# A change to a kernel

A Trainium2 kernel in Tile for eight cores. Each change is traced through the code before it is run; then its result is given, and at the end why.

## The inputs

From the reference program:

~~~python
kernel_name = 'mk_seq_postln_d1_jaxref_r8_668b85'
~~~

The reference program's inputs, by name, type and shape, before any split over the cores:

~~~text
L0_attn_x: bfloat16 [1, 2048, 128]
L0_attn_q_proj_weight: bfloat16 [128, 128]
L0_attn_k_proj_weight: bfloat16 [128, 128]
L0_attn_v_proj_weight: bfloat16 [128, 128]
L0_attn_o_proj_weight: bfloat16 [128, 128]
L0_ffn_ln1_w: bfloat16 [128]
L0_ffn_ln1_b: bfloat16 [128]
L0_ffn_w_qkv: bfloat16 [128, 384]
L0_ffn_w_proj: bfloat16 [128, 128]
L0_ffn_ln2_w: bfloat16 [128]
L0_ffn_ln2_b: bfloat16 [128]
L0_ffn_gate_w: bfloat16 [128, 8]
L0_ffn_gate_b: bfloat16 [8]
L0_ffn_w1: bfloat16 [8, 128, 512]
L0_ffn_w2: bfloat16 [8, 512, 128]
~~~

## The kernel

This version passes the check below.

~~~python
import numpy as np
import ml_dtypes
from concourse import mybir
import concourse.bass as bass
AF = mybir.ActivationFunctionType
ALU = mybir.AluOpType
F32 = mybir.dt.float32
F16 = mybir.dt.float16
BF = mybir.dt.bfloat16
U32 = mybir.dt.uint32
G8 = [list(range(8))]
SCALE = float(1.0 / np.sqrt(8.0))
EPS = 1e-5
SHIFT2 = 40.0
def input_shard_spec():
    return {}
def _tables():
    inv = 1.0 / 10000.0 ** (np.arange(0, 8, 2, dtype=np.float32) / 8)
    ang = np.arange(2048, dtype=np.float32)[:, None] * inv.astype(np.float32)
    cos, sin = np.cos(ang), np.sin(ang)
    p = np.arange(128)
    d = p % 8
    C = cos[:, d // 2].T
    S = sin[:, d // 2].T * np.where(d % 2 == 0, -1.0, 1.0)[:, None]
    CS = np.stack([C, S], 1).reshape(128, 2, 16, 16, 8)
    CS = np.ascontiguousarray(CS.transpose(2, 0, 1, 4, 3)).reshape(4, 4, 128, 2, 128)
    CS = np.ascontiguousarray(CS.transpose(0, 2, 3, 1, 4)).reshape(4, 128, 2, 512).astype(np.float16)
    hm = (p[:, None] // 8 == np.arange(16)[None, :]).astype(np.float32)
    r, pp = p[:, None] // 16, p[:, None] % 16
    ii = np.arange(16)[None, :]
    dm = np.stack([np.where(8 * pp + r <= 8 * ii + c, 3e38, 0.0) for c in range(8)], 1)
    kk = np.arange(128)[None, :]
    cau = (128 * np.arange(8)[:, None] + 8 * (kk % 16) + kk // 16)[None] - 8 * p[:, None, None]
    ipm = np.zeros((128, 256), np.float32)
    ipm[p, p] = 1.0
    ipm[p, 128 + (p ^ 1)] = 1.0
    return CS, hm, dm.astype(ml_dtypes.bfloat16), ipm.astype(ml_dtypes.bfloat16), cau.astype(np.float16)
def kernel(tc, ins, outs):
    nc = tc.nc
    CS, hm, dm, ipm, cau = _tables()
    d_cs = nc.inline_tensor(CS, name="tab_cs")
    d_hm = nc.inline_tensor(hm, name="tab_hm")
    d_dm = nc.inline_tensor(np.ascontiguousarray(dm), name="tab_dm")
    d_id = nc.inline_tensor(np.eye(128, dtype=np.float32), name="tab_id")
    d_ip = nc.inline_tensor(ipm, name="tab_ip")
    d_cau = nc.inline_tensor(np.ascontiguousarray(cau), name="tab_cau")
    d_io = nc.inline_tensor(np.tile(np.arange(8, dtype=np.float32), (128, 1)), name="tab_iota")
    LO, HI = float(2.0 ** -120), float(2.0 ** 100)
    x = ins["L0_attn_x"]
    out = outs[0]
    with (
        tc.sbuf_pool(name="const", bufs=1) as cp,
        tc.sbuf_pool(name="pp", bufs=6) as ppool,
        tc.sbuf_pool(name="wk", bufs=2) as wk,
        tc.psum_pool(name="sc", bufs=2) as scp,
        tc.psum_pool(name="acc", bufs=1) as accp,
        tc.psum_pool(name="ms", bufs=2) as msp,
    ):
        head = tc.manual_schedule(engines={mybir.EngineType.PE, mybir.EngineType.Activation, mybir.EngineType.DVE})
        head.__enter__()
        pid = nc.vector.partition_id()
        xn = cp.tile([128, 2, 1024], BF, name="xn")
        xv = x[0].rearrange("(t p r) d -> p t (r d)", t=2, p=128, r=8)
        wq = cp.tile([128, 4, 128], BF, name="wq")
        ip = cp.tile([128, 256], BF, name="ip")
        idf = cp.tile([128, 128], F32, name="idf")
        cs = cp.tile([128, 2, 2048], F16, name="cs")
        hmt = cp.tile([128, 16], F32, name="hmt")
        dma = cp.tile([128, 8, 16], BF, name="dma")
        iot = cp.tile([128, 8], F32, name="iot")
        idb = ip[:, 0:128]
        def wld(eng, n, k):
            eng.dma_start(out=wq[:, n, :], in_=ins[f"L0_attn_{k}_proj_weight"][:, :])
        nc.sync.dma_start(out=xn[:, 0, :], in_=xv[:, 0, :])
        nc.scalar.dma_start(out=ip[:], in_=d_ip[:])
        wld(nc.sync, 1, "k")
        nc.scalar.dma_start(out=hmt[:], in_=d_hm[:])
        wld(nc.sync, 0, "q")
        nc.sync.dma_start(out=cs[:, :, 0:512], in_=d_cs[:][0])
        nc.sync.dma_start(out=cs[:, :, 512:1024], in_=d_cs[:][1])
        wld(nc.sync, 2, "v")
        nc.sync.dma_start(out=xn[:, 1, :], in_=xv[:, 1, :])
        nc.sync.dma_start(out=dma[:], in_=d_dm[:])
        nc.sync.dma_start(out=cs[:, :, 1024:1536], in_=d_cs[:][2])
        nc.sync.dma_start(out=cs[:, :, 1536:2048], in_=d_cs[:][3])
        wld(nc.sync, 3, "o")
        nc.sync.dma_start(out=idf[:], in_=d_id[:])
        wqkv = cp.tile([128, 384], BF, name="wqkv")
        nc.sync.dma_start(out=wqkv[:], in_=ins["L0_ffn_w_qkv"][:, :])
        wpr = cp.tile([128, 128], BF, name="wpr")
        nc.sync.dma_start(out=wpr[:], in_=ins["L0_ffn_w_proj"][:, :])
        lnb = cp.tile([128, 4], BF, name="lnb")
        for n, k in enumerate(("ln1_w", "ln1_b", "ln2_w", "ln2_b")):
            nc.sync.dma_start(out=lnb[:, n:n + 1], in_=ins[f"L0_ffn_{k}"][:].rearrange("(p o) -> p o", o=1))
        gwb = cp.tile([128, 8], BF, name="gwb")
        nc.sync.dma_start(out=gwb[:], in_=ins["L0_ffn_gate_w"][:, :])
        gbb = cp.tile([1, 8], BF, name="gbb")
        nc.sync.dma_start(out=gbb[:], in_=ins["L0_ffn_gate_b"][:].rearrange("(o e) -> o e", o=1))
        nc.sync.dma_start(out=iot[:], in_=d_io[:])
        w1 = cp.tile([128, 8, 512], BF, name="w1")
        nc.sync.dma_start(out=w1[:], in_=ins["L0_ffn_w1"][:, :, :].rearrange("e d h -> d e h"))
        w2 = cp.tile([128, 4, 8, 128], BF, name="w2")
        for c in range(4):
            nc.sync.dma_start(out=w2[:, c, :, :], in_=ins["L0_ffn_w2"][:, 128 * c:128 * c + 128, :].rearrange("e p d -> p e d"))
        mh = cp.tile([128, 2], F32, name="mh")
        nc.vector.memset(mh[:], -0.5)
        one1 = cp.tile([1, 128], F32, name="one1")
        nc.vector.memset(one1[:], 1.0)
        v1 = cp.tile([128, 16, 16, 9], F16, name="v1")
        nc.gpsimd.memset(v1[:, :, :, 8:9], 1.0)
        dP = [cp.tile([128, 16, 128], BF, name=f"dP{k}") for k in range(8)]
        for k in range(1, 8):
            nc.gpsimd.memset(dP[k][:, :, 0:16 * k], 0.0)
        pays = []
        for t in range(2):
            pay = cp.tile([128, 272], F16, name=f"pay{t}")
            nc.gpsimd.memset(pay[:, 128:272].rearrange("p (h e) -> p h e", e=9)[:, :, 8:9], 1.0)
            pays.append(pay)
        rxs = [cp.tile([128, 8, 272], F16, name=f"rx{t}") for t in range(2)]
        ros = [cp.tile([128, 8, 128], BF, name=f"ro{t}") for t in range(2)]
        recs = cp.tile([128, 4, 16], F32, name="recs")
        xT = cp.tile([128, 2, 8, 8, 16], BF, name="xT")
        xTf = xT[:].rearrange("p t k r q -> p (t k r q)")
        k1 = cp.tile([128, 2048], F16, name="k1")
        wT = cp.tile([128, 6, 128], BF, name="wT")
        qbd1 = cp.tile([128, 2, 16, 128], F16, name="qbd1")
        qbd2 = cp.tile([128, 2, 16, 128], F16, name="qbd2")
        hmx = cp.tile([128, 16, 128], F16, name="hmx")
        dmt = cp.tile([128, 16], BF, name="dmt")
        xoT = cp.tile([128, 2, 128], BF, name="xoT")
        WQ, WQS, WK, WKS, WV, WO = range(6)
        def tr_w(specs, cpy=None, pool=msp, tag="ms"):
            ps = pool.tile([128, 2, 128], BF, name="ps_w", tag=tag)
            for n, (src, sw, dst) in enumerate(specs):
                nc.tensor.transpose(ps[:, n, :], wq[:, src, :], ip[:, 128 * sw:128 * sw + 128])
            d0 = specs[0][2]
            (cpy or nc.vector.tensor_copy)(wT[:, d0:d0 + len(specs), :], ps[:, 0:len(specs), :])
        def half_x(t, hf, cpy):
            ps = msp.tile([128, 4, 128], BF, name="ps_x", tag="ms")
            for r in range(4):
                nc.tensor.transpose(ps[:, r, :], xn[:, t, 512 * hf + 128 * r:512 * hf + 128 * r + 128], idb)
            cpy(xT[:, t, :, 4 * hf:4 * hf + 4, :].rearrange("p k r q -> p r k q"), ps[:].rearrange("p r (k q) -> p r k q", q=16))
        def kmm(kb0, nb, pool, tag):
            n = 128 * nb
            ps = pool.tile([128, 2, 256], F32, name="ps_k", tag=tag)
            for w in range(2):
                nc.tensor.matmul(ps[:, w, 0:n], wT[:, (WK, WKS)[w], :], xTf[:, 128 * kb0:128 * kb0 + n], start=True, stop=True)
            return ps
        def kmul(kb0, nb, ps):
            n = 128 * nb
            t1 = wk.tile([128, 2, 256], F16, name="rt1", tag="rt1", bufs=3)
            nc.vector.tensor_tensor(t1[:, :, 0:n], ps[:, :, 0:n], cs[:, :, 128 * kb0:128 * kb0 + n], op=ALU.mult)
            return t1
        def kadd(kb0, nb, t1, eng):
            n = 128 * nb
            eng.tensor_tensor(k1[:, 128 * kb0:128 * kb0 + n], t1[:, 0, 0:n], t1[:, 1, 0:n], op=ALU.add)
        def kpart(kb0, nb, pool, tag, add=None):
            kadd(kb0, nb, kmul(kb0, nb, kmm(kb0, nb, pool, tag)), add or nc.vector)
        def chunk_v(ch, cpy=None):
            ps = msp.tile([128, 4, 128], F32, name="ps_v", tag="ms")
            for b in range(4):
                o = 512 * ch + 128 * b
                nc.tensor.matmul(ps[:, b, :], xTf[:, o:o + 128], wT[:, WV, :], start=True, stop=True)
            (cpy or nc.vector.tensor_copy)(v1[:, 4 * ch:4 * ch + 4, :, 0:8], ps[:].rearrange("p b (h e) -> p b h e", e=8))
        def bd(dst, src, h0=0, h1=16, eng=None):
            (eng or nc.vector).tensor_tensor(dst[:, h0:h1, :], hmx[:, h0:h1, :], src.unsqueeze(1).to_broadcast([128, h1 - h0, 128]), op=ALU.mult)
        def q_x(t):
            nc.vector.tensor_copy(xoT[:, t, :].rearrange("p (k q) -> p k q", q=16), xT[:, t, :, bass.ds(pid, 1), :].rearrange("p k o q -> p k (o q)"))
        def q_mm(t):
            ps = msp.tile([128, 2, 128], F32, name="ps_q", tag="ms")
            for w in range(2):
                nc.tensor.matmul(ps[:, w, :], wT[:, (WQ, WQS)[w], :], xoT[:, t, :], start=True, stop=True)
            return ps
        def q_mul(t, ps):
            tq = cs[:, :, 1024 * t:1024 * t + 1024].rearrange("p w (k r q) -> p w k r q", k=8, r=8)
            t1 = wk.tile([128, 2, 128], F16, name="qt", tag="qt")
            nc.vector.tensor_tensor(t1[:].rearrange("p w (k q) -> p w k q", q=16), ps[:].rearrange("p w (k q) -> p w k q", q=16), tq[:, :, :, bass.ds(pid, 1), :].rearrange("p w k o q -> p w k (o q)"), op=ALU.mult)
            return t1
        def q_add(t1):
            q1 = wk.tile([128, 128], F16, name="q1", tag="q1")
            nc.vector.tensor_tensor(q1[:], t1[:, 0, :], t1[:, 1, :], op=ALU.add)
            return q1
        pend = []
        def flush(k=0):
            while len(pend) > k:
                pend.pop(0)()
        LAG = 2
        def group(qbd, t, acc, subs, bias=0.0, nm=None):
            ps = scp.tile([128, 2, 512], F32, name="ps_s", tag="sc")
            off = 0
            pvs = []
            for kT, vfn, h0, nh, first, last, i0, diag in subs:
                n = 128 - i0
                hb = nh // 2
                w = hb * n
                for b in range(2):
                    o = ps[:, b, off:off + w]
                    hs = slice(h0 + b * hb, h0 + (b + 1) * hb)
                    if nm is not None:
                        nc.tensor.matmul(o, one16[:], nm[:, hs, i0:128], start=True, stop=False)
                    if nm is not None and diag:
                        nc.tensor.matmul(o, idb, dmn[:, 0:hb, 0:n], start=False, stop=False)
                    nc.tensor.matmul(o, kT, qbd[:, t, hs, i0:128], start=nm is None, stop=True)
                if diag:
                    P = dP[i0 // 16][:, h0:h0 + nh, :]
                else:
                    P = ppool.tile([128, 8, 128], BF, name="P", tag="P")
                pvs.append((P, off, w, subs[len(pvs)]))
                off += w
            for P, o, w, (kT, vfn, h0, nh, first, last, i0, diag) in pvs:
                hb = nh // 2
                nc.scalar.activation(P[:, 0:nh, i0:128].rearrange("p (b j) n -> p b j n", b=2), ps[:, :, o:o + w].rearrange("p b (j n) -> p b j n", j=hb), AF.Exp, scale=SCALE, bias=bias)
                if diag:
                    pv = P[:, 0:nh, i0:i0 + 16]
                    nc.vector.tensor_tensor(pv, pv, dmt[:].unsqueeze(1).to_broadcast([128, nh, 16]), op=ALU.min)
            def do_pv():
                for P, o, w, (kT, vfn, h0, nh, first, last, i0, diag) in pvs:
                    for j in range(nh):
                        nc.tensor.matmul(acc[:, h0 + j, :], P[:, j, :], vfn(h0 + j), start=first and h0 + j == 0, stop=last, skip_group_check=True)
            pend.append(do_pv)
            flush(LAG)
        def rstd(src, dst):
            nc.gpsimd.tensor_tensor(dst, src, mh[:, 0:src.shape[1]], op=ALU.pow)
        def ln_stats(y):
            st = wk.tile([128, 6], F32, name="st", tag="st")
            nc.vector.bn_stats(st[:], y)
            mv = wk.tile([128, 2], F32, name="mv", tag="mv")
            nc.vector.bn_aggr(mv[:], st[:])
            return mv
        x1s = [cp.tile([128, 128], F32, name=f"x1_{t}") for t in range(2)]
        def normalise(acc, ri):
            rec = recs[:, ri, :]
            nc.vector.reciprocal(rec, acc[:, :, 8])
            att = wk.tile([128, 16, 8], F16, name="att", tag="att")
            nc.vector.tensor_tensor(att[:], acc[:, :, 0:8], rec.unsqueeze(2).to_broadcast([128, 16, 8]), op=ALU.mult)
            return att
        idh = cp.tile([128, 128], F16, name="idh")
        nc.gpsimd.tensor_copy(idh[:], idb[:])
        lnf = cp.tile([128, 4], F32, name="lnf")
        gwf = cp.tile([128, 8], F32, name="gwf")
        gbf = cp.tile([1, 8], F32, name="gbf")
        def proj(att, w, res, name):
            ps = msp.tile([128, 128], F16, name="ps_at", tag="ms")
            nc.tensor.transpose(ps[:], att[:].rearrange("p h e -> p (h e)"), idh[:])
            aT = wk.tile([128, 128], F16, name="aT", tag="aT")
            nc.vector.tensor_copy(aT[:], ps[:])
            yield
            py = msp.tile([128, 128], F32, name="ps_y", tag="ms")
            nc.tensor.matmul(py[:], aT[:], w, start=True, stop=True)
            y = wk.tile([128, 128], F32, name=name, tag=name)
            nc.vector.tensor_tensor(y[:], py[:], res, op=ALU.add)
            yield
            return y
        def fin1(t, acc):
            att = normalise(acc, t)
            yield
            y = yield from proj(att, wT[:, WO, :], xn[:, t, bass.ds(pid * 128, 128)], "y1")
            mv = ln_stats(y[:])
            tt = wk.tile([128, 2], F32, name="tt", tag="tt")
            nc.vector.tensor_scalar(tt[:, 0:1], mv[:, 1:2], EPS, None, op0=ALU.add)
            rt = wk.tile([128, 1], F32, name="rt", tag="rt")
            nc.vector.reciprocal(rt[:], tt[:, 0:1])
            nc.vector.tensor_scalar(tt[:, 1:2], mv[:, 1:2], rt[:], EPS, op0=ALU.mult, op1=ALU.add)
            rr = wk.tile([128, 2], F32, name="rr", tag="rr")
            rstd(tt[:], rr[:])
            yield
            x1 = x1s[t]
            nc.vector.tensor_scalar(x1[:], y[:], mv[:, 0:1], rr[:, 0:1], op0=ALU.subtract, op1=ALU.mult)
            z = wk.tile([128, 128], F32, name="z", tag="z")
            nc.vector.tensor_scalar(z[:], x1[:], rr[:, 1:2], None, op0=ALU.mult)
            yield
            pz = msp.tile([128, 128], F32, name="ps_z", tag="ms")
            nc.tensor.transpose(pz[:], z[:], idf[:])
            xf = wk.tile([128, 128], F32, name="xf", tag="xf")
            nc.vector.tensor_scalar(xf[:], pz[:], lnf[:, 0:1], lnf[:, 1:2], op0=ALU.mult, op1=ALU.add)
            xh = wk.tile([128, 2, 128], F16, name="xh", tag="xh")
            nc.vector.tensor_copy(xh[:, 0, :], xf[:])
            nc.vector.tensor_tensor(xh[:, 1, :], xf[:], xh[:, 0, :], op=ALU.subtract)
            yield
            yield
            pay = pays[t]
            pk = msp.tile([128, 128], F32, name="ps_k2", tag="ms")
            for q in range(2):
                nc.tensor.matmul(pk[:], wqkv[:, 128:256], xh[:, q, :], start=q == 0, stop=q == 1)
            nc.vector.tensor_copy(pay[:, 0:128], pk[:])
            yield
            pv = msp.tile([128, 128], F32, name="ps_v2", tag="ms")
            for q in range(2):
                nc.tensor.matmul(pv[:], xh[:, q, :], wqkv[:, 256:384], start=q == 0, stop=q == 1)
            nc.vector.tensor_copy(pay[:, 128:272].rearrange("p (h e) -> p h e", e=9)[:, :, 0:8], pv[:].rearrange("p (h e) -> p h e", e=8))
            yield
            with tc.collective(replica_groups=G8, shared_outs=[rxs[t][:]], sems=1) as cc:
                (r,) = cc.sems
                cc.remote_dma_broadcast_einops(rxs[t][:], pay[:], remote_sem=r, repeat="R p f -> S p R f")
                cc.wait_inc(r, 16, acquire=[rxs[t][:]])
            pq = msp.tile([128, 128], F32, name="ps_q2", tag="ms")
            for q in range(2):
                nc.tensor.matmul(pq[:], wqkv[:, 0:128], xh[:, q, :], start=q == 0, stop=q == 1)
            q2 = wk.tile([128, 128], F16, name="q2", tag="q2")
            nc.vector.tensor_copy(q2[:], pq[:])
            yield
            bd(qbd2[:, t], q2[:], 0, 8)
            yield
            bd(qbd2[:, t], q2[:], 8, 16)
            yield
        bads = cp.tile([128, 2], F16, name="bads")
        rxb = cp.tile([128, 8, 2], F16, name="rxb")
        ones1 = cp.tile([128, 1], F16, name="ones1")
        nc.gpsimd.memset(ones1[:], 1.0)
        preok = cp.tile([128, 16], F32, name="preok")
        avg = cp.tile([128, 128], F32, name="avg")
        nc.gpsimd.memset(avg[:], 1.0 / 128.0)
        wgc = cp.tile([128, 8], F32, name="wgc")
        gB = cp.tile([128, 8], F32, name="gB")
        iou = cp.tile([128, 8], U32, name="iou")
        def in_range(dst, src, prev):
            nc.vector.scalar_tensor_tensor(dst, src, LO, prev, op0=ALU.is_ge, op1=ALU.mult)
            nc.vector.scalar_tensor_tensor(dst, src, HI, dst, op0=ALU.is_le, op1=ALU.mult)
        def flag_pre():
            nc.vector.memset(preok[:], 1.0)
            for ri in range(3):
                in_range(preok[:], recs[:, ri, :], preok[:])
        def flag_local():
            in_range(preok[:], recs[:, 3, :], preok[:])
            fm = wk.tile([128, 1], F32, name="fm", tag="fm")
            nc.vector.tensor_reduce(fm[:], preok[:], axis=mybir.AxisListType.X, op=ALU.min)
            nc.vector.tensor_scalar(bads[:], fm[:].to_broadcast([128, 2]), -1.0, 1.0, op0=ALU.mult, op1=ALU.add)
        def flag_send():
            with tc.collective(replica_groups=G8, shared_outs=[rxb[:]], sems=1) as cc:
                (r,) = cc.sems
                cc.remote_dma_broadcast_einops(rxb[:], bads[:], remote_sem=r, repeat="R p f -> S p R f")
                cc.wait_inc(r, 16, acquire=[rxb[:]])
        fi = cp.tile([1, 1], mybir.dt.int32, name="fi")
        def flag_value():
            pf = msp.tile([1, 16], F32, name="ps_f", tag="ms")
            nc.tensor.matmul(pf[:], ones1[:], rxb[:].rearrange("p r f -> p (r f)"), start=True, stop=True)
            fs = wk.tile([1, 1], F32, name="fs", tag="fs")
            nc.vector.tensor_reduce(fs[:], pf[:], axis=mybir.AxisListType.X, op=ALU.add)
            nc.vector.tensor_copy(fi[:], fs[:])
        def gate_consts():
            nc.vector.tensor_copy(iou[:], iot[:])
            wg = wk.tile([128, 8], F32, name="wg", tag="wg")
            nc.vector.tensor_scalar(wg[:], gwf[:], lnf[:, 2:3], None, op0=ALU.mult)
            yield
            yield
            pm = msp.tile([128, 2, 8], F32, name="ps_g", tag="ms")
            nc.tensor.matmul(pm[:, 0, :], avg[:], wg[:], start=True, stop=True)
            nc.tensor.matmul(pm[:, 1, :], one1[:], gbf[:], start=True, stop=False)
            nc.tensor.matmul(pm[:, 1, :], lnf[:, 3:4].to_broadcast([128, 128]), gwf[:], start=False, stop=True)
            nc.vector.tensor_tensor(wgc[:], wg[:], pm[:, 0, :], op=ALU.subtract)
            nc.vector.tensor_copy(gB[:], pm[:, 1, :])
            yield
        def rstd1(mv, name):
            r = wk.tile([128, 1], F32, name=name, tag=name)
            nc.vector.tensor_scalar(mv[:, 1:2], mv[:, 1:2], EPS, None, op0=ALU.add)
            nc.gpsimd.tensor_tensor(r[:], mv[:, 1:2], mh[:, 0:1], op=ALU.pow)
            return r
        def send_out(t, cur):
            mv = ln_stats(cur[:])
            rr = rstd1(mv, "rro")
            ob = wk.tile([128, 128], BF, name="ob", tag="ob")
            nc.vector.tensor_scalar(ob[:], cur[:], mv[:, 0:1], rr[:], op0=ALU.subtract, op1=ALU.mult)
            with tc.collective(replica_groups=G8, shared_outs=[ros[t][:]], sems=1) as cc:
                (r,) = cc.sems
                cc.remote_dma_broadcast_einops(ros[t][:], ob[:], remote_sem=r, repeat="R p f -> S p R f")
                cc.wait_inc(r, 16, acquire=[ros[t][:]])
            nc.sync.dma_start(out=out[0].rearrange("(t p r) d -> t p (r d)", t=2, p=128, r=8)[t], in_=ros[t][:].rearrange("p r d -> p (r d)"))
        def gate(t, acc, tail, fill, hook):
            x1 = x1s[t]
            att = normalise(acc, 2 + t)
            if tail:
                hook(0)
            fill(2)
            yield
            ps = msp.tile([128, 128], F16, name="ps_at", tag="ms")
            nc.tensor.transpose(ps[:], att[:].rearrange("p h e -> p (h e)"), idh[:])
            aT = wk.tile([128, 128], F16, name="aT", tag="aT")
            nc.vector.tensor_copy(aT[:], ps[:])
            fill(1)
            yield
            py = msp.tile([128, 128], F32, name="ps_y", tag="ms")
            nc.tensor.matmul(py[:], aT[:], wpr[:], start=True, stop=True)
            x2 = wk.tile([128, 128], F32, name="x2", tag="x2")
            nc.vector.tensor_tensor(x2[:], py[:], x1[:], op=ALU.add)
            fill(1)
            mv = ln_stats(x2[:])
            rr = rstd1(mv, "rr2")
            r0 = wk.tile([128, 128], F32, name="r0", tag="r0")
            nc.gpsimd.tensor_tensor(r0[:], x1[:], x2[:], op=ALU.add)
            if tail:
                hook(1)
            yield
            px = msp.tile([128, 128], F32, name="ps_z", tag="ms")
            nc.tensor.transpose(px[:], x2[:], idf[:])
            xt = wk.tile([128, 128], F32, name="xt2", tag="xt2")
            (nc.scalar.copy if tail else nc.vector.tensor_copy)(xt[:], px[:])
            fill(2)
            yield
            pl = msp.tile([128, 8], F32, name="ps_l", tag="ms")
            nc.tensor.matmul(pl[:], xt[:], wgc[:], start=True, stop=True)
            lg = wk.tile([128, 8], F32, name="lg", tag="lg")
            nc.vector.scalar_tensor_tensor(lg[:], pl[:], rr[:], gB[:], op0=ALU.mult, op1=ALU.add)
            z = wk.tile([128, 128], F16, name="zh", tag="zh")
            nc.vector.tensor_scalar(z[:], x2[:], mv[:, 0:1], rr[:], op0=ALU.subtract, op1=ALU.mult)
            mx = wk.tile([128, 8], F32, name="mx", tag="mx")
            nc.vector.max(mx[:], lg[:])
            ix = wk.tile([128, 8], U32, name="ix", tag="ix")
            nc.vector.max_index(ix[:], mx[:], lg[:])
            ohh = wk.tile([128, 8], F16, name="ohh", tag="ohh")
            nc.vector.tensor_tensor(ohh[:], iou[:], ix[:, 0:1].to_broadcast([128, 8]), op=ALU.is_equal)
            fill(2)
            pz = msp.tile([128, 128], F16, name="ps_zh", tag="ms")
            nc.tensor.transpose(pz[:], z[:], idh[:])
            xh = wk.tile([128, 128], F16, name="xg", tag="xg")
            if tail:
                nc.scalar.activation(xh[:], pz[:], AF.Identity, scale=lnf[:, 2:3], bias=lnf[:, 3:4])
            else:
                nc.vector.tensor_scalar(xh[:], pz[:], lnf[:, 2:3], lnf[:, 3:4], op0=ALU.mult, op1=ALU.add)
            fill(2)
            yield
            if not tail:
                yield
            return r0, ohh, xh
        def mask_x(xm, xh, ohh, e0, n, pool, tag):
            po = pool.tile([128, n, 128], F32, name="ps_oh", tag=tag)
            for e in range(n):
                nc.tensor.matmul(po[:, e, :], ohh[:, e0 + e:e0 + e + 1].to_broadcast([128, 128]), idh[:], start=True, stop=True)
            nc.vector.tensor_tensor(xm[:, e0:e0 + n, :], po[:], xh[:].unsqueeze(1).to_broadcast([128, n, 128]), op=ALU.mult)
        def fin2a(t, acc):
            r0, ohh, xh = yield from gate(t, acc, False, lambda n: None, None)
            xm = wk.tile([128, 8, 128], F16, name="xm", tag="xm")
            for hf in range(2):
                mask_x(xm, xh, ohh, 4 * hf, 4, msp, "ms")
                yield
            flag_pre()
            oh = wk.tile([128, 8], F32, name="oh", tag="oh")
            nc.vector.tensor_scalar(oh[:], ohh[:], 0.5, None, op0=ALU.mult)
            ph = msp.tile([128, 4, 128], F32, name="ps_h", tag="ms")
            for c in range(4):
                for e in range(8):
                    nc.tensor.matmul(ph[:, c, :], w1[:, e, 128 * c:128 * c + 128], xm[:, e, :], start=e == 0, stop=e == 7)
                    if e % 4 == 3:
                        yield
            hT = wk.tile([128, 4, 128], F16, name="hT", tag="hT", bufs=1)
            u = wk.tile([128, 4, 128], F32, name="gu", tag="gu", bufs=1)
            hs = wk.tile([128, 4, 128], F32, name="hs", tag="hs", bufs=1)
            nc.vector.tensor_copy(hs[:], ph[:])
            nc.vector.tensor_tensor(u[:], hs[:], hs[:], op=ALU.mult)
            nc.vector.scalar_tensor_tensor(u[:], u[:], float(1.0 / 0.044715), hs[:], op0=ALU.add, op1=ALU.mult)
            yield
            yield
            nc.scalar.activation(u[:], u[:], AF.Tanh, scale=float(np.sqrt(2 / np.pi) * 0.044715))
            nc.vector.scalar_tensor_tensor(hT[:], u[:], 1.0, hs[:], op0=ALU.add, op1=ALU.mult)
            yield
            yield
            cur = r0
            for hf in range(2):
                py = msp.tile([128, 4, 128], F32, name="ps_y2", tag="ms")
                for c in range(4):
                    nc.tensor.matmul(py[:], hT[:, c, :], w2[:, c, 4 * hf:4 * hf + 4, :], start=c == 0, stop=c == 3)
                    if c < 3:
                        yield
                for e in range(4):
                    nxt = wk.tile([128, 128], F32, name="x3", tag="x3")
                    nc.vector.scalar_tensor_tensor(nxt[:], py[:, e, :], oh[:, 4 * hf + e:4 * hf + e + 1], cur[:], op0=ALU.mult, op1=ALU.add)
                    cur = nxt
                yield
            send_out(t, cur)
            yield
        def fin2b(t, acc, hook):
            jn = [0]
            jk = accp.tile([128, 512], F32, name="junk", tag="aA")
            def fill(n):
                for _ in range(n):
                    nc.tensor.matmul(jk[:], wqkv[:, 0:128], w1[:, jn[0] % 8, :], start=True, stop=True)
                    jn[0] += 1
            nc.scalar.activation(gel[:], mh[:, 0:1], AF.Gelu_apprx_tanh)
            r0, ohh, xh = yield from gate(t, acc, True, fill, hook)
            xm = wk.tile([128, 8, 128], F16, name="xm", tag="xm")
            mask_x(xm, xh, ohh, 0, 2, msp, "ms")
            mask_x(xm, xh, ohh, 2, 2, msp, "ms")
            py = accp.tile([128, 128], F32, name="ps_yb", tag="aB")
            hTs = {}
            def first(p):
                ph = scp.tile([128, 2, 4, 128], F32, name="ps_hb", tag="sc")
                for e in range(2):
                    for c in range(4):
                        nc.tensor.matmul(ph[:, e, c, :], w1[:, 2 * p + e, 128 * c:128 * c + 128], xm[:, 2 * p + e, :], start=True, stop=True)
                hTs[p] = wk.tile([128, 2, 4, 128], F16, name="hTb", tag="hTb")
                nc.scalar.activation(hTs[p][:], ph[:], AF.Gelu_apprx_tanh)
            def second(p):
                for e in range(2):
                    for c in range(4):
                        nc.tensor.matmul(py[:], hTs[p][:, e, c, :], w2[:, c, 2 * p + e, :], start=p + e + c == 0, stop=p == 3 and e == 1 and c == 3)
            first(0)
            mask_x(xm, xh, ohh, 4, 2, msp, "ms")
            first(1)
            mask_x(xm, xh, ohh, 6, 2, msp, "ms")
            second(0)
            first(2)
            second(1)
            first(3)
            second(2)
            if hook:
                hook(2)
            second(3)
            cur = wk.tile([128, 128], F32, name="x3", tag="x3")
            nc.vector.tensor_tensor(cur[:], py[:], r0[:], op=ALU.add)
            yield
            send_out(t, cur)
            yield
        gel = cp.tile([128, 1], F32, name="gel")
        def step(gen, n=1):
            for _ in range(n):
                if gen is not None and next(gen, 1) is None:
                    pass
        def chain(*fs):
            for f in fs:
                f()
                yield
        VC, SC = nc.vector.tensor_copy, nc.scalar.copy
        jsrc = cp.tile([128, 512], BF, name="jsrc")
        nc.vector.memset(jsrc[:], 0.0)
        jkt = accp.tile([128, 512], F32, name="junk0", tag="aB")
        def warm(n):
            for _ in range(n):
                nc.tensor.matmul(jkt[:], jsrc[:, 0:128], jsrc[:], start=True, stop=True)
        warm(6)
        half_x(0, 0, SC)
        tr_w([(1, 0, WK), (1, 1, WKS)], VC, scp, "sc")
        half_x(0, 1, VC)
        tr_w([(0, 0, WQ), (0, 1, WQS)], VC, scp, "sc")
        nc.scalar.copy(hmx[:], hmt[:].unsqueeze(2).to_broadcast([128, 16, 128]))
        kps = kmm(0, 1, scp, "sc")
        q_x(0)
        qps = q_mm(0)
        tr_w([(2, 0, WV)], SC, scp, "sc")
        warm(1)
        t1 = kmul(0, 1, kps)
        t2 = q_mul(0, qps)
        kadd(0, 1, t1, nc.vector)
        q1 = q_add(t2)
        chunk_v(0, SC)
        bd(qbd1[:, 0], q1[:], 0, 4)
        bd(qbd1[:, 0], q1[:], 4, 8)
        half_x(1, 0, SC)
        half_x(1, 1, SC)
        head.__exit__(None, None, None)
        nc.vector.tensor_copy(dmt[:], dma[:, bass.ds(pid, 1), :].rearrange("p o i -> p (o i)"))
        bd(qbd1[:, 0], q1[:], 8, 16)
        accA1 = accp.tile([128, 16, 9], F32, name="accA1", tag="aA")
        accB1 = accp.tile([128, 16, 9], F32, name="accB1", tag="aB")
        def blk(t, kb, h0, nh, lastkb):
            i0 = 16 * (kb - 8 * t) if kb >= 8 * t else 0
            return (k1[:, 128 * kb:128 * kb + 128], lambda h: v1[:, kb, h, :], h0, nh, kb == 0, kb == lastkb, i0, kb >= 8 * t)
        def l1(t, acc, lastkb, *items, nm=None):
            group(qbd1, t, acc, [blk(t, kb, h0, nh, lastkb) for kb, h0, nh in items], nm=nm)
        qh = {}
        def q_t1():
            qh[0] = q_mul(1, q_mm(1))
        def q_t1b():
            qh[1] = q_add(qh[0])
        def late_consts():
            nc.gpsimd.tensor_copy(lnf[:], lnb[:])
            nc.gpsimd.tensor_copy(gwf[:], gwb[:])
            nc.gpsimd.tensor_copy(gbf[:], gbb[:])
        PL = nc.gpsimd
        KP = lambda kb, nb=2, eng=None: (lambda: kpart(kb, nb, msp, "ms", eng))
        def seqf(*fs):
            def go():
                for f in fs:
                    f()
            return go
        bg = chain(seqf(KP(1, 1), lambda: q_x(1)), KP(2), seqf(q_t1, q_t1b),
                   lambda: (bd(qbd1[:, 1], qh[1][:], 0, 8), bd(qbd1[:, 1], qh[1][:], 8, 16, PL)),
                   KP(4), lambda: chunk_v(1), KP(6), lambda: None, lambda: tr_w([(3, 0, WO)]),
                   seqf(KP(8, 1), late_consts), KP(9, 1), lambda: chunk_v(2), KP(10, 1), KP(11, 1), KP(12, 1), KP(13, 1), lambda: chunk_v(3), KP(14, 1), KP(15, 1))
        with tc.manual_schedule(engines={mybir.EngineType.PE, mybir.EngineType.Activation}):
            A = lambda *it: (lambda: l1(0, accA1, 7, *it))
            B = lambda *it: (lambda: l1(1, accB1, 7, *it))
            H = lambda k: [(k, 0, 8), (k, 8, 8)]
            b0, b1, b2, b3, b4, b5, b6, b7 = (H(k) for k in range(8))
            seq = [A(i) for k in range(3) for i in H(k)]
            seq += [B(b0[0]), A((4, 0, 16)), B(b0[1]), A((3, 0, 8), (6, 0, 8)), B(b1[0]), A((3, 8, 8), (6, 8, 8)), B(b1[1]),
                    A((5, 0, 16), (7, 0, 16)), B(b2[0]), B(b2[1]), B(b3[0]), B(b3[1])]
            seq2 = [B(b4[0]), B(b4[1])] + [B(i) for k in (8, 9) for i in H(k)] + [B(b5[0]), B(b5[1])]
            seq2 += [B((10, 0, 8), (15, 0, 8)), B(b6[0]), B((11, 0, 8), (14, 0, 8)), B((12, 0, 16)), B((10, 8, 8), (15, 8, 8)), B(b6[1]),
                     B((13, 0, 16)), B((11, 8, 8), (14, 8, 8)), B(b7[0]), B(b7[1])]
            for g in seq:
                g()
                step(bg)
            f1a = None
            for n, g in enumerate(seq2):
                g()
                step(bg)
                if n >= 2:
                    f1a = f1a or fin1(0, accA1)
                    step(f1a)
            step(f1a, 50)
            accA2 = accp.tile([128, 16, 9], F32, name="accA2", tag="aA")
            def l2(t, src, slot, acc, first, last, nm=None):
                rx = rxs[src]
                vv = rx[:, slot, 128:272].rearrange("p (h e) -> p h e", e=9)
                for h0 in (0, 8):
                    group(qbd2, t, acc, [(rx[:, slot, 0:128], lambda h: vv[:, h, :], h0, 8, first, last, 0, False)], bias=-SHIFT2 if nm is None else 0.0, nm=nm)
                    yield
            f1b = None
            for s in range(8):
                for _ in l2(0, 0, s, accA2, s == 0, False):
                    if f1b is None and s >= 1:
                        f1b = fin1(1, accB1)
                    step(f1b)
            step(f1b, 50)
            gc = gate_consts()
            for s in range(8):
                for _ in l2(0, 1, s, accA2, False, s == 7):
                    step(gc)
            accB2 = accp.tile([128, 16, 9], F32, name="accB2", tag="aB")
            f2a = None
            cnt = 0
            for src in range(2):
                for s in range(8):
                    for _ in l2(1, src, s, accB2, src == 0 and s == 0, src == 1 and s == 7):
                        cnt += 1
                        if cnt == 2:
                            f2a = fin2a(0, accA2)
                        step(f2a)
            flush()
            step(f2a, 50)
            def hook(k):
                (flag_local, flag_send, flag_value)[k]()
            step(fin2b(1, accB2, hook), 60)
        flagv = nc.values_load(fi[0:1, 0:1], min_val=0, max_val=4096)
        with tc.If(flagv > 0):
            one16 = cp.tile([16, 128], F32, name="one16")
            nc.vector.memset(one16[:], 1.0)
            dmn = cp.tile([128, 8, 128], BF, name="dmn")
            nc.gpsimd.memset(dmn[:], 0.0)
            nc.vector.tensor_scalar(dmn[:, :, 0:16], dmt[:].unsqueeze(1).to_broadcast([128, 8, 16]), 1.0, -1e30, op0=ALU.is_lt, op1=ALU.mult)
            cau_t = cp.tile([128, 8, 128], F16, name="cau_t")
            nc.sync.dma_start(out=cau_t[:], in_=d_cau[:])
            cf = cp.tile([128, 1], F32, name="cf")
            nc.vector.tensor_copy(cf[:], iot[:, bass.ds(pid, 1)])
            cmask = cp.tile([128, 8, 128], F32, name="cmask")
            nc.vector.tensor_scalar(cmask[:], cau_t[:], cf[:], -3e38, op0=ALU.is_gt, op1=ALU.mult)
            sm = cp.tile([128, 512], F32, name="sm")
            mxs = cp.tile([128, 16, 4], F32, name="mxs")
            mxm = cp.tile([128, 16], F32, name="mxm")
            nmb = cp.tile([16, 16, 128], F32, name="nmb")
            def rowmax(qbd, t, chunks):
                for h in range(16):
                    for n, (kc, mk) in enumerate(chunks):
                        ps = scp.tile([128, 512], F32, name="ps_m", tag="sc")
                        nc.tensor.matmul(ps[:], qbd[:, t, h, :], kc, start=True, stop=True)
                        src = ps
                        if mk is not None:
                            nc.vector.tensor_tensor(sm[:], ps[:], mk, op=ALU.add)
                            src = sm
                        nc.vector.tensor_reduce(mxs[:, h, n:n + 1], src[:], axis=mybir.AxisListType.X, op=ALU.max)
                nc.vector.tensor_reduce(mxm[:], mxs[:, :, 0:len(chunks)], axis=mybir.AxisListType.X, op=ALU.max)
                pm = msp.tile([16, 128], F32, name="ps_mt", tag="ms")
                nc.tensor.transpose(pm[:], mxm[:], idf[:])
                mt = wk.tile([16, 128], F32, name="mt", tag="mt")
                nc.vector.tensor_scalar(mt[:], pm[:], -1.0, None, op0=ALU.mult)
                nc.vector.tensor_tensor(nmb[:], mt[:].unsqueeze(1).to_broadcast([16, 16, 128]), idf[0:16, 0:16].unsqueeze(2).to_broadcast([16, 16, 128]), op=ALU.mult)
            for t in range(2):
                cm = cmask[:].rearrange("p k n -> p (k n)")
                rowmax(qbd1, t, [(k1[:, 512 * c:512 * c + 512], None if c < 2 * t else cm[:, 512 * (c - 2 * t):512 * (c - 2 * t) + 512]) for c in range(2 * t + 2)])
                acc = accp.tile([128, 16, 9], F32, name=f"accS{t}", tag="aA")
                for kb in range(8 * t + 8):
                    for h0 in (0, 8):
                        l1(t, acc, 8 * t + 7, (kb, h0, 8), nm=nmb)
                flush()
                step(fin1(t, acc), 60)
            for t in range(2):
                rowmax(qbd2, t, [(rxs[src][:, 4 * a:4 * a + 4, 0:128], None) for src in range(2) for a in range(2)])
                acc = accp.tile([128, 16, 9], F32, name=f"accT{t}", tag="aA")
                for src in range(2):
                    for sl in range(8):
                        for _ in l2(t, src, sl, acc, src == 0 and sl == 0, src == 1 and sl == 7, nmb):
                            pass
                flush()
                step(fin2b(t, acc, lambda k: None), 60)
~~~

## The check

Each version is built for the chip and then run in the instruction-level simulator with its race detector on. The run must end, and the outputs must be finite and agree with the reference within bounds. A version can fail by a data race, a semaphore race, a deadlock, NaN or inf, wrong values, a read of memory that it has not written, or a refusal by the build. The simulator fills memory that was never written with NaN and refuses most reads of bytes that still belong to an earlier tile. Tile gives a tile its slot at its first write; tiles of one tag take their slots in the order in which the code first writes them, while other ready work may be reordered; a deadlock over slots is found when the kernel is built.

## Change 1, to the kernel above

~~~diff
--- before.py
+++ after.py
@@ -58,6 +58,8 @@
     ):
         head = tc.manual_schedule(engines={mybir.EngineType.PE, mybir.EngineType.Activation, mybir.EngineType.DVE})
         head.__enter__()
+        jsrc = cp.tile([128, 512], BF, name="jsrc")
+        nc.vector.memset(jsrc[:], 0.0)
         pid = nc.vector.partition_id()
         xn = cp.tile([128, 2, 1024], BF, name="xn")
         xv = x[0].rearrange("(t p r) d -> p t (r d)", t=2, p=128, r=8)
@@ -109,12 +111,9 @@
         v1 = cp.tile([128, 16, 16, 9], F16, name="v1")
         nc.gpsimd.memset(v1[:, :, :, 8:9], 1.0)
         dP = [cp.tile([128, 16, 128], BF, name=f"dP{k}") for k in range(8)]
-        for k in range(1, 8):
-            nc.gpsimd.memset(dP[k][:, :, 0:16 * k], 0.0)
         pays = []
         for t in range(2):
             pay = cp.tile([128, 272], F16, name=f"pay{t}")
-            nc.gpsimd.memset(pay[:, 128:272].rearrange("p (h e) -> p h e", e=9)[:, :, 8:9], 1.0)
             pays.append(pay)
         rxs = [cp.tile([128, 8, 272], F16, name=f"rx{t}") for t in range(2)]
         ros = [cp.tile([128, 8, 128], BF, name=f"ro{t}") for t in range(2)]
@@ -519,8 +518,6 @@
                 f()
                 yield
         VC, SC = nc.vector.tensor_copy, nc.scalar.copy
-        jsrc = cp.tile([128, 512], BF, name="jsrc")
-        nc.vector.memset(jsrc[:], 0.0)
         jkt = accp.tile([128, 512], F32, name="junk0", tag="aB")
         def warm(n):
             for _ in range(n):
@@ -530,7 +527,10 @@
         tr_w([(1, 0, WK), (1, 1, WKS)], VC, scp, "sc")
         half_x(0, 1, VC)
         tr_w([(0, 0, WQ), (0, 1, WQS)], VC, scp, "sc")
-        nc.scalar.copy(hmx[:], hmt[:].unsqueeze(2).to_broadcast([128, 16, 128]))
+        nc.scalar.copy(hmx[:, 0:8, :], hmt[:, 0:8].unsqueeze(2).to_broadcast([128, 8, 128]))
+        nc.gpsimd.tensor_copy(hmx[:, 8:16, :], hmt[:, 8:16].unsqueeze(2).to_broadcast([128, 8, 128]))
+        for k in range(1, 8):
+            nc.gpsimd.memset(dP[k][:, :, 0:16 * k], 0.0)
         kps = kmm(0, 1, scp, "sc")
         q_x(0)
         qps = q_mm(0)
@@ -545,9 +545,9 @@
         bd(qbd1[:, 0], q1[:], 4, 8)
         half_x(1, 0, SC)
         half_x(1, 1, SC)
+        bd(qbd1[:, 0], q1[:], 8, 16)
+        nc.vector.tensor_copy(dmt[:], dma[:, bass.ds(pid, 1), :].rearrange("p o i -> p (o i)"))
         head.__exit__(None, None, None)
-        nc.vector.tensor_copy(dmt[:], dma[:, bass.ds(pid, 1), :].rearrange("p o i -> p (o i)"))
-        bd(qbd1[:, 0], q1[:], 8, 16)
         accA1 = accp.tile([128, 16, 9], F32, name="accA1", tag="aA")
         accB1 = accp.tile([128, 16, 9], F32, name="accB1", tag="aB")
         def blk(t, kb, h0, nh, lastkb):
@@ -561,6 +561,8 @@
         def q_t1b():
             qh[1] = q_add(qh[0])
         def late_consts():
+            for pay in pays:
+                nc.gpsimd.memset(pay[:, 128:272].rearrange("p (h e) -> p h e", e=9)[:, :, 8:9], 1.0)
             nc.gpsimd.tensor_copy(lnf[:], lnb[:])
             nc.gpsimd.tensor_copy(gwf[:], gwb[:])
             nc.gpsimd.tensor_copy(gbf[:], gbb[:])
~~~

### Trace

1. The hunks in order.
 - Hunk 1 creates `jsrc` and its DVE memset at the top of `head`, ahead of `partition_id`.
 - Hunk 2 removes the Pool memsets of `dP[1..7]` and of the ones columns in both `pay` tiles.
 - Hunk 3 removes the old `jsrc` lines.
 - Hunk 4 splits the fill of `hmx`: heads 0 to 7 on ScalarE, heads 8 to 15 on Pool, with the `dP` memsets following.
 - Hunk 5 puts `bd(qbd1[:, 0], q1[:], 8, 16)` and the `dmt` copy inside `head`, in swapped order.
 - Hunk 6 puts the `pay` ones memsets into `late_consts`.

2. `jsrc`: `warm(6)` is the first reader, with `jsrc[:, 0:128]` and `jsrc[:]`. The memset covers all 512 columns and precedes it in program order on another engine, so Tile adds the wait. The name has one definition left, and the tile has the same size in the same `bufs=1` pool.

3. Is all of `hmx` written under the right indices? ScalarE writes `hmx[:, 0:8, :]` from `hmt[:, 0:8]`, shape [128, 8, 128]. Pool writes `hmx[:, 8:16, :]` from `hmt[:, 8:16]`, same shape. Together they give 16 heads with no gap or overlap. Source and destination are SBUF, so Pool's lack of PSUM access does not matter. The fp32 to F16 values are 0 and 1, hence exact. The `hmt` DMA on the scalar queue is issued before either copy.

4. Readers of the Pool half: `bd(qbd1[:, 0], q1[:], 8, 16)` on DVE, later `bd(qbd1[:, 1], ..., 8, 16, PL)` on Pool, and `bd(qbd2...)`. The DVE readers are cross-engine dependencies that Tile waits on. For Pool after Pool, the Trainium skill's GPSIMD engine page warns that consecutive instructions are no barrier between cores. Here partition p is both written and read by the same core, and the read is a tracked dependency besides.

5. Can the DVE wait inside `head` close a cycle? `head` fixes the order of PE, Activation and DVE only. The Pool copy needs only the `hmt` DMA. Earlier Pool work is memsets plus `idh` from `ip`, itself DMA-fed. None of it waits for DVE output in `head`. The DVE `bd` waits for Pool, and Pool does not wait back, so there is no cycle.

6. The `dmt` copy in `head` reads `dma`, loaded on the sync queue after `xn[:, 1, :]`. That load writes fresh memory and waits for no compute. `pid` was produced on DVE at the start, and `q_x(0)` already indexes with it there. The first reader of `dmt` is the `ALU.min` of a diagonal block in `group`, after the copy. The swap with `bd` touches disjoint tiles.

7. PSUM slots: neither moved DVE instruction makes a new tile. Tag `sc` still sees WK, WQ, `ps_k`, WV; tag `ms` still sees two `half_x`, `ps_q`, `ps_v`, two `half_x`. First-write order is intact. `q1` in `wk` has two slots; the other `q1`, from `q_t1b`, comes later.

8. Are the `dP` zeros present before the PV matmul? For k=1 the memset covers columns 0 to 15, for k=4 0 to 63, for k=7 0 to 111. The exponential writes `i0:128` with i0=16k, starting at 16, 64 and 112. `dP[0]` needs no memset. The memsets stand before the first `group`, and the matmul reads `P[:, j, :]` over all 128 columns, so Tile makes it wait for the memset and the exponential.

9. Does `late_consts` run before `fin1`? `bg` lists `KP(1,1)` with `q_x`, `KP(2)`, `q_t1`, the `bd` pair, `KP(4)`, `chunk_v(1)`, `KP(6)`, the empty item, `tr_w`, then `KP(8,1)` with `late_consts`: item 10. `seq` has 6+7+5=18 groups, each stepping `bg` once, so it runs at the 10th. `fin1(0, ...)` starts only at n=2 of `seq2`.

10. Bytes of `pay`: fin1 writes 0:128 and, of each 9-wide group, elements 0 to 7; the memset writes element 8 of all 16 groups. Every column of 272 is written before `remote_dma_broadcast_einops` reads `pay[:]`, a tracked read that waits for Pool. The loop covers both tiles, and `pay` there is local to `late_consts`. The fallback `fin1` in the `If` never overwrites element 8, so the ones persist.

11. Weighing: no moved write lands after its reader, no semaphore is hand-made, and collectives are unchanged. The riskiest new access is the DVE `bd` reading Pool-written `hmx[:, 8:16, :]` inside `head`; it is closed by `nc.gpsimd.tensor_copy(hmx[:, 8:16, :], ...)` standing earlier in the trace and depending only on a DMA. The forecast is a pass.

Verdict before the run: it passes the check (chance of passing: 90 in 100).

### Result

The version passed the check.

## Why change 1 passed

A near version read memory that it had not written, or went out of bounds:

~~~text
concourse.bass_interp.WorkerFailure: Worker process crashed during simulation: 1 (exit code 1), 2 (exit code 1), 3 (exit code 1), 4 (exit code 1), 5 (exit code 1), 6 (exit code 1), 7 (exit code 1), 8 (exit code 1)
Worker 1 raised RuntimeError: Attempt to read data for sbuf tensor dmt_188 (id: 46) accessed memory that's uninitialized
(The other workers' errors are in this exception's `raised`, and on stderr.)
~~~

From that version to this one:

~~~diff
--- before.py
+++ after.py
@@ -547,4 +547,5 @@
         half_x(1, 1, SC)
         bd(qbd1[:, 0], q1[:], 8, 16)
+        nc.vector.tensor_copy(dmt[:], dma[:, bass.ds(pid, 1), :].rearrange("p o i -> p (o i)"))
         head.__exit__(None, None, None)
         accA1 = accp.tile([128, 16, 9], F32, name="accA1", tag="aA")
@@ -573,7 +574,5 @@
                     f()
             return go
-        def dmt_own():
-            nc.vector.tensor_copy(dmt[:], dma[:, bass.ds(pid, 1), :].rearrange("p o i -> p (o i)"))
-        bg = chain(seqf(KP(1, 1), dmt_own, lambda: q_x(1)), KP(2), seqf(q_t1, q_t1b),
+        bg = chain(seqf(KP(1, 1), lambda: q_x(1)), KP(2), seqf(q_t1, q_t1b),
                    lambda: (bd(qbd1[:, 1], qh[1][:], 0, 8), bd(qbd1[:, 1], qh[1][:], 8, 16, PL)),
                    KP(4), lambda: chunk_v(1), KP(6), lambda: None, lambda: tr_w([(3, 0, WO)]),
~~~

The easiest place to break was `dmt`. Its first reader is the diagonal branch of `group`, `nc.vector.tensor_tensor(pv, pv, dmt[:].unsqueeze(1)..., op=ALU.min)`. In this version the write `nc.vector.tensor_copy(dmt[:], dma[:, bass.ds(pid, 1), :]...)` stands before `head.__exit__`, so it is traced before any `l1` call.

The near version put that copy in `dmt_own`, inside the first item of `bg`. The loop is `g()` then `step(bg)`. The first `g` is `A((0, 0, 8))`: with t=0 and kb=0, `kb >= 8 * t` holds, so it is diagonal and reads `dmt` while `bg` has run nothing. Its message names `dmt_188` as uninitialized, which fits exactly. Tile's dependencies follow traced accesses, so a write traced later cannot feed an earlier read; the code order and the message agree with that.

The change's other moved writes keep this order. `hmx` is filled as heads 0:8 and 8:16 before its `bd` readers. The `dP` memsets precede the first `group`. The `pay` ones run in `late_consts`, the tenth `bg` item, before `fin1` first starts in `seq2`.

The trace in hindsight. The forecast was right. Step 6 decided it: it names the `ALU.min` in `group` as the first reader of `dmt` and places the copy before it. It does not work out that the very first group is diagonal, which is what makes the order tight. Step 9 is right in its count, "18 groups" from "6+7+5". The code gives 6 from the first line, 7 from the next `seq +=` line and 5 from `A((5, 0, 16), (7, 0, 16))` through `B(b3[1])`, and the 7 are `B(b0[0])` to `B(b1[1])`: `B, A, B, A, B, A, B`. So 18 stands. The pass settles the doubts on `hmx`, `dP` and `pay` for the simulator; a chip run is not run.

To carry over. When an initialising write moves into or out of a generator stepped between work items, check whether the first item already reads it before the generator's first step, as a diagonal first group does with its mask here.
